# A change to a kernel

A Trainium2 kernel in raw Bass. Each change is traced through the code before it is run; then its result is given, and at the end why.

## The inputs

From the reference program:

~~~python
kernel_name = 'mk_xattn_ffn_d4_seqx_r4_f92e62'
~~~

The reference program's inputs, by name, type and shape:

~~~text
x: float32 [4, 1024, 256]
ctx_1024: float32 [4, 77, 256]
mask_1x1xSxS2_ik0: int32 [1, 1, 1024, 77]
L0_xattn_Wq: float32 [256, 256]
L0_xattn_bq: float32 [256]
L0_xattn_Wk: float32 [256, 256]
L0_xattn_bk: float32 [256]
L0_xattn_Wv: float32 [256, 256]
L0_xattn_bv: float32 [256]
L0_xattn_Wo: float32 [256, 256]
L0_xattn_bo: float32 [256]
L0_ffn_signatures_raw: float32 [64, 256]
L0_ffn_knot_values: float32 [8]
L0_ffn_temperature: float32 [1]
L0_ffn_compress_w1: float32 [256, 64]
L0_ffn_compress_b1: float32 [64]
L0_ffn_compress_w2: float32 [64, 2]
L0_ffn_compress_b2: float32 [2]
L0_ffn_spline_w1: float32 [64, 2, 16]
L0_ffn_spline_b1: float32 [64, 16]
L0_ffn_spline_w2: float32 [64, 16, 1]
L0_ffn_spline_b2: float32 [64, 1]
L0_ffn_directions: float32 [64, 256]
L0_ffn_norm_gamma: float32 [256]
L0_ffn_norm_beta: float32 [256]
L0_ffn_output_scale: float32 [1]
L1_xattn_Wq: float32 [256, 256]
L1_xattn_bq: float32 [256]
L1_xattn_Wk: float32 [256, 16]
L1_xattn_bk: float32 [16]
L1_xattn_Wv: float32 [256, 16]
L1_xattn_bv: float32 [16]
L1_xattn_Wo: float32 [256, 256]
L1_xattn_bo: float32 [256]
L1_ffn_router: float32 [256, 8]
L1_ffn_experts_gate: float32 [8, 256, 128]
L1_ffn_experts_up: float32 [8, 256, 128]
L1_ffn_experts_down: float32 [8, 128, 256]
L1_ffn_shared_gate: float32 [256, 256]
L1_ffn_shared_up: float32 [256, 256]
L1_ffn_shared_down: float32 [256, 256]
L2_xattn_w1_w: float32 [256, 256]
L2_xattn_w1_b: float32 [256]
L2_xattn_w2_w: float32 [256, 512]
L2_xattn_w2_b: float32 [256]
L2_ffn_group_centroids: float32 [8, 256]
L2_ffn_expert_centroids: float32 [32, 256]
L2_ffn_bias: float32 [32]
L2_ffn_wg: float32 [32, 256, 512]
L2_ffn_wu: float32 [32, 256, 512]
L2_ffn_wd: float32 [32, 512, 256]
L2_ffn_sg: float32 [256, 512]
L2_ffn_su: float32 [256, 512]
L2_ffn_sd: float32 [512, 256]
L3_xattn_w_out: float32 [256, 256]
L3_xattn_b_out: float32 [256]
L3_ffn_w1: float32 [1024, 256]
L3_ffn_conv_w: float32 [1024, 1, 3]
L3_ffn_conv_b: float32 [1024]
L3_ffn_w2: float32 [256, 1024]
~~~

## The kernel

This version passes the check below. Parts that the changes do not touch are left out, as marked.

~~~python
import concourse.bass as bass
from concourse import mybir
from contextlib import ExitStack
import numpy as np
f32 = mybir.dt.float32
bf16 = mybir.dt.bfloat16
i32 = mybir.dt.int32
u32 = mybir.dt.uint32
f32r = mybir.dt.float32r
ALU = mybir.AluOpType
ACT = mybir.ActivationFunctionType
AX = mybir.AxisListType.X
P = 128
B, S, D = 4, 1024, 256
KC = D // P
CTX, CTXP = 77, 80
H, DH = 16, 16
HH = H // 2
BLK = HH * CTXP // P
G = 2
TT = 4
TOK = TT * P
GT = G * TT
NT, NCL, TPC = 64, 8, 8
CH, GRID, KNOTS = 64, 16, 8
E1, DE = 8, 128
E2, G2, K2, HE = 32, 8, 4, 512
CAP = int(B * S / E2 * K2 * 1.25)
# ... lines 29 to 37 left out
NH = B * G
# ... lines 39 to 48 left out
class Sems:
    def __init__(self, nc, ctx):
        self.nc, self.ctx, self.all = nc, ctx, []
    def one(self, name):
        s = self.ctx.enter_context(self.nc.semaphore(name))
# ... lines 54 to 69 left out
def build(nc, a, out):
    top = ExitStack()
    with top:
        x1 = nc.dram_tensor("x_after_l2", (B, S, D), f32, kind="Internal").ap()
        buf = nc.dram_tensor("expert_in", (E2 * CAP, D), f32, kind="Internal").ap()
        oute = nc.dram_tensor("expert_out", (E2 * CAP, D), f32, kind="Internal").ap()
        slots = nc.dram_tensor("slots", (B * G, P, TT * K2), u32, kind="Internal").ap()
        gates = nc.dram_tensor("gates", (B * G, P, TT * K2), f32, kind="Internal").ap()
        def sbt(name, shape, dt=f32, ctx=top):
            return ctx.enter_context(nc.sbuf_tensor(name, shape, dt))
        GP = [top.enter_context(nc.psum_tensor(f"GP{g}", [P, 1024], f32)) for g in range(G)]
        SC = [top.enter_context(nc.psum_tensor(f"SC{g}", [P, 1024], f32)) for g in range(G)]
        ident = sbt("ident", [P, P])
        identb = sbt("identb", [P, P], bf16)
        onesf = sbt("onesf", [P, P])
        headof = sbt("headof", [P, HH])
        blockhead = sbt("blockhead", [P, BLK, HH])
        eps = sbt("eps", [P, 1])
        common = dict(nc=nc, a=a, sbt=sbt, GP=GP, SC=SC, ident=ident, identb=identb, onesf=onesf,
                      headof=headof, blockhead=blockhead, eps=eps, x1=x1, buf=buf, oute=oute,
                      slots=slots, gates=gates, out=out)
        scattered = [top.enter_context(nc.semaphore(f"scattered{g}")) for g in range(G)]
# ... lines 92 to 101 stand in the diff
    return ap.rearrange("p (j n) -> p j n", j=2)[:, :, 0:4 * CTXP].rearrange("p j (h k) -> p j h k", k=CTXP)[:, :, :, 0:CTX]
def heads(pr):
# ... lines 104 to 136 left out
def attention_pe(nc, pe, T, sm, n, queries, qwait, Kbd, Vbd, SC, GP, ident, identb, mask, between=None):
# ... lines 138 to 169 left out
def attention_dve(nc, dve, T, sm, n, link, SC, between=None):
    for slot in range(UNITS + 1):
        for g in range(G):
            u = slot
            if u < UNITS:
# ... lines 175 to 180 left out
                nc.vector.tensor_tensor(pr, src, bc_last(mx, CTX), ALU.subtract).then_inc(sm["shifted"][g], 1)
# ... lines 182 to 190 left out
def attention_act(nc, act, T, sm, n, GP, scale, between=None):
# ... lines 192 to 211 left out
def attention_pool(nc, pool, T, sm, n, between=None):
# ... lines 213 to 218 left out
        if between is not None:
            between(v)
# ... lines 221 to 226 stand in the diff
    w = {}
    w["raw"] = sb("raw", [P, sum(k * n for _, k, n in SPLIT_WEIGHTS)])
    at = 0
    for name, k, n in SPLIT_WEIGHTS:
        w[name] = w["raw"][:, at:at + k * n].rearrange("p (k n) -> p k n", k=k)
        at += k * n
# ... lines 233 to 236 left out
    w["before"] = sb("before", [P, P], bf16)
    w["onesb"] = sb("onesb", [P, P], bf16)
    return w
NXA = 5
# ... lines 241 to 247 left out
def attention_units():
    units, at, after = [], {}, {}
    for h in range(NH + 2):
        for layer, half in ((0, h), (1, h - 2)):
            if 0 <= half < NH:
                for u in range(UNITS):
                    at[(h + 1) * PERIOD + (EARLY if layer and half >= NH - 2 else layer * UNITS) + u] = len(units)
                    units.append((layer, half, u))
# ... lines 256 to 262 stand in the diff
            return sbt(name, shape, dt, ctx)
        def two(name, shape, dt=f32):
            return [sb(f"{name}_{g}", shape, dt) for g in range(G)]
        X = [sb(f"X{i}", [P, TT, D]) for i in range(NXA)]
        XN, XP = two("XN", [P, TT, D]), sb("XP", [P, TT, D])
        XT = sb("XT", [P, KC, TOK])
        QT, OT = two("QT", [P, KC, TOK]), two("OT", [P, KC, TOK])
# ... lines 270 to 274 left out
        router1, route2, iota32, count, ctxT, before, onesb = (W[n] for n in ("router1", "route2", "iota32", "count", "ctxT", "before", "onesb"))
# ... lines 276 to 306 left out
        HG = sb("HG", [P, TOK])
# ... lines 308 to 319 left out
        with pre:
# ... lines 321 to 323 left out
            raw, sgs, hi = (XN[0][0:NT, i, :] for i in range(3))
# ... lines 325 to 353 left out
            def _(sp):
# ... lines 355 to 365 left out
            def _(pool):
# ... lines 367 to 386 left out
            def _(dve):
# ... lines 388 to 409 left out
                nc.vector.tensor_tensor(sgs[:, :], raw[:, :], hi[:, :], ALU.add).then_inc(quant, 1)
# ... lines 411 to 424 left out
            def _(act):
# ... lines 426 to 430 left out
            def _(pe):
# ... lines 432 to 443 left out
        with rnd:
# ... lines 445 to 462 left out
            x_in, x_out = ([sm_all.one(f"t_{n}{i}") for i in range(NXA)] for n in ("x_in", "x_out"))
            xmidv = xmid.rearrange("b (g t p) d -> (b g) p t d", g=G, p=P)
# ... lines 465 to 469 left out
            with nc.Block() as block:
                @block.sync
                def _(sp):
                    def load(h):
                        if h >= NXA:
                            sp.wait_ge(x_out[h % NXA], 16 * (h // NXA))
                        sp.dma_start(X[h % NXA][:, :, :], xv[h]).then_inc(x_in[h % NXA], 16)
                    def context(b):
                        sp.wait_ge(k_psum, b)
                        sp.wait_ge(crep_ready, b)
# ... lines 480 to 486 stand in the diff
                        sp.dma_start(dst, src).then_inc(late_in, 16)
                    for e in range(NZERO):
                        sp.dma_start(buf[e * P * ZR * ZREP:(e + 1) * P * ZR * ZREP, :].rearrange("(p z r) n -> p z (r n)", p=P, r=ZR),
                                     bc_at(zeros[:, :], 1, ZREP))\
                            .then_inc(zero_in, 16)
                    for h in range(-1, NH + 3):
                        if h >= 0 and h % G == 0 and h // G + 1 < B:
                            context(h // G + 1)
                        if h >= 3:
                            store(h - 3)
# ... lines 497 to 503 stand in the diff
                    def normalise(n):
# ... lines 505 to 507 left out
                    def add_row(h, row, ready, done):
                        pool.wait_ge(ready, h + 1)
                        x = X[h % NXA][:, :, :]
                        nc.gpsimd.tensor_tensor(x, x, bc_at(row[:, :], 1, TT), add).then_inc(done, 1)
                    def add_spline(h):
# ... lines 513 to 515 left out
                        nc.gpsimd.tensor_tensor(x, x, XN[h % G][:, :, :], add).then_inc(x2_ready, 1)
# ... lines 517 to 564 left out
                def _(act):
                    def root(h, var, mv, sd, done):
                        act.wait_ge(var, h + 1)
                        nc.scalar.activation(sd[:, :], mv[:, :, 1], ACT.Sqrt, bias=eps[:, :]).then_inc(done, 1)
# ... lines 569 to 573 left out
                    def take_xt(h, ready, done):
                        act.wait_ge(ready, h + 1)
                        nc.scalar.activation(flat(XT), mid[:, :], ACT.Copy).then_inc(done, 1)
# ... lines 577 to 585 left out
                    def take_ot(n):
# ... lines 587 to 590 left out
                        nc.scalar.activation(OT[layer][:, u // TT, u % TT * P:(u % TT + 1) * P], unit_output(ptrans), ACT.Copy).then_inc(ot_ready, 1)
# ... lines 592 to 613 left out
                    def take_hidden(h):
                        act.wait_ge(hid_psum, h + 1)
                        nc.scalar.activation(HG[0:CH, :], wide[0:CH, TOK:2 * TOK], ACT.Gelu, bias=cb1c[:, :]).then_inc(hid_ready, 1)
# ... lines 617 to 676 left out
                def _(pe):
# ... lines 678 to 836 left out
                def _(dve):
# ... lines 838 to 947 left out
                    for h in range(-1, NH + 3):
                        p, c1, c2, c3, c = h + 1, h - 1, h - 2, h - 3, context_of(h)
                        for s in range(PERIOD):
# ... lines 951 to 969 left out
                            if s == 6 and p < NH:
                                if p >= G:
                                    dve.wait_ge(x_in[p % NXA], 16 * len(range(p % NXA + (NXA if p % NXA < G else 0), p + 1, NXA)))
# ... lines 973 to 1013 left out
NX = 4
NRING = 3
# ... lines 1016 to 1019 left out
def ff_steps():
    steps, gate_up, down, pending = [], {}, {}, []
    for h in range(NH + 2):
        for s in range(slots_of(h)):
# ... lines 1024 to 1026 left out
            elif s in range(5, 9) and h <= NH:
                step = ("C", h - 2, s - 5) if 0 <= h - 2 else None
# ... lines 1029 to 1034 left out
                if len(pending) > LAG_DOWN:
                    down[h, s] = pending.pop(0)
# ... lines 1037 to 1044 stand in the diff
CLOSES = [not (kind == "C" and e < FFN2 - 1 or kind == "A" and e == E1) for kind, h, e in STEPS]
TAKES = [sum(CLOSES[:q + 1]) for q in range(len(STEPS))]
# ... lines 1047 to 1050 left out
def step_of(kind, h, e):
    return STEPS.index((kind, h, e))
def ln_no(h, which):
    i = h // G
    return {1: max(1, 3 * i), 2: 3 * i + 2, 3: 3 * i + 4 - (i == LAST_I)}[which]
def split_no(h, which):
    i = h // G
    return max(1, 2 * i) if which == 1 else 2 * i + 3 - (i == LAST_I)
def ring_no(h, which):
    if which == 1:
        return h if h < 2 else 2 * h - 2
    return 2 * h + 3 if h < NH - 2 else 2 * h + 2 - (h - (NH - 2))
def ring_user(n):
    for h in range(NH):
# ... lines 1065 to 1071 stand in the diff
            return sbt("ff_" + name, shape, dt, ctx)
        def two(name, shape, dt=f32):
# ... lines 1074 to 1084 stand in the diff
        high, low = ({n: sb(f"{n}_{part}", [P, k, c], f32r) for n, k, c in SPLIT_WEIGHTS} for part in ("hi", "lo"))
        WS = (high, low)
        XTs = [[sb(f"XT{part}_{i}", [P, KC, TOK], f32r) for part in ("hi", "lo")] for i in range(NRING)]
        Hs = [[sb(f"H{part}_{i}", [P, TOK], f32r) for part in ("hi", "lo")] for i in range(2)]
        HF = two("HF", [P, TOK])
        X = two("X", [P, TT, D]) + T["X"]
        ctxN = sb("ctxN", [CTXP, D])
        w1_2, w2_2, router1, route2, b1_2c, b2_2r, bias2r, iota32, count, ctxT, before, onesb = (
            W[n] for n in ("w1_2", "w2_2", "router1", "route2", "b1_2c", "b2_2r", "bias2r", "iota32", "count", "ctxT", "before", "onesb"))
        m1 = two("m1", [P, TT])
        coef = two("coef", [P, TT, E1])
        prob = two("prob", [P, TT, E1])
        top8, idx8, idxf = two("top8", [P, TT, 8]), two("idx8", [P, TT, 8], u32), two("idxf", [P, TT, 8])
        ssq = two("ssq", [P, TT])
# ... lines 1099 to 1105 stand in the diff
        slot_in, slot_out = two("slot_in", [P, TT, K2], u32), two("slot_out", [P, TT, K2], u32)
        far, place = two("far", [P, TT, K2]), two("place", [P, TT, K2])
        xmidv, x1v = (v.rearrange("b (g t p) d -> (b g) p t d", g=G, p=P) for v in (xmid, x1))
        ctxTv = a["ctx_T"].rearrange("b (k p) n -> b p k n", p=P)
        rnd = ExitStack()
        with rnd:
            sm_all = Sems(nc, rnd)
            sm = {n: sm_all.pair("f_" + n) for n in (
                "var_ready", "sd_ready", "rstd_ready", "xn_ready", "xt_psum", "xt_ready", "xt_high", "xt_low", "q_psum", "q_ready",
# ... lines 1115 to 1117 left out
            split_high, vector_low, pool_low = (sm_all.one("f_" + n) for n in ("split_high", "vector_low", "pool_low"))
            gu_psum, silu_ready, h_mult, h_high, h_low, dn_psum, dn_taken, vchain, achain, ctx_in = (
                sm_all.one("f_" + n) for n in ("gu_psum", "silu_ready", "h_mult", "h_high", "h_low", "dn_psum", "dn_taken", "vchain", "achain", "ctx_in"))
            x_in, x_out = ([sm_all.one(f"f_{n}{i}") for i in range(NX)] for n in ("x_in", "x_out"))
            def nth(h):
                return h // G + 1
            with nc.Block() as block:
                @block.sync
                def _(sp):
                    for h in range(NX):
                        if h == G:
                            sp.wait_ge(vector_low, len(VECTOR_LOW))
                            sp.wait_ge(pool_low, len(POOL_LOW))
                        sp.dma_start(X[h][:, :, :], xmidv[h]).then_inc(x_in[h], 16)
# ... lines 1132 to 1134 left out
                    for h in range(NH + 2):
                        if h >= 3 and h - 3 < NH:
                            c = h - 3
                            sp.wait_ge(dn_taken, TAKES[step_of("C", c, FFN2 - 1)])
# ... lines 1139 to 1144 stand in the diff
                            g = c % G
                            sp.wait_ge(sm["slots_ready"][g], nth(c))
                            sp.dma_start(slots[c], slot_out[g][:, :, :].rearrange("p t k -> p (t k)")).then_inc(sm["stored"][g], 16)
                            sp.dma_start(gates[c], gk[g][:, :, :].rearrange("p t k -> p (t k)")).then_inc(sm["stored"][g], 16)
# ... lines 1149 to 1153 left out
                    sp.wait_ge(dn_taken, TAKES[step_of("C", c, FFN2 - 1)])
                    sp.dma_start(x1v[c], X[c % NX][:, :, :]).then_inc(x_out[c % NX], 16)
                    for i in range(NX):
                        sp.wait_ge(x_out[i], 16 * (NH // NX))
# ... lines 1158 to 1160 left out
                def _(pool):
                    def low_hidden(q):
                        hi, lo = Hs[q % 2]
                        pool.wait_ge(h_high, q + 1)
                        nc.gpsimd.tensor_tensor(lo[:, :], HF[q % 2][:, :], hi[:, :].bitcast(f32), ALU.subtract).then_inc(h_low, 1)
                    def add_bias(h):
                        g = h % G
                        pool.wait_ge(sm["xn_ready"][g], ln_no(h, 2))
                        x = X[h % NX][:, :, :]
                        nc.gpsimd.tensor_tensor(x, x, bc_at(b2_2r[:, :], 1, TT), ALU.add).then_inc(sm["x_bias"][g], 1)
                    def scatter(h, t, half):
# ... lines 1172 to 1174 left out
                        for k in range(half * (K2 // 2), (half + 1) * (K2 // 2)):
                            nc.gpsimd.indirect_dma_start(
# ... lines 1177 to 1189 stand in the diff
                            if s in range(0, 4) and 3 <= h <= NH + 1:
                                scatter(h - 3, s // 2 + 2, s % 2)
# ... lines 1192 to 1195 left out
                    for g in range(G):
                        pool.wait_ge(scattered[g], B * (16 * TT * K2))
                @block.scalar
                def _(act):
                    link = Chain(act, achain)
                    def root(h, which):
                        g = h % G
                        act.wait_ge(sm["var_ready"][g], ln_no(h, which))
                        nc.scalar.activation(T["sd"][g][:, :], T["mv"][g][:, :, 1], ACT.Sqrt, bias=eps[:, :]).then_inc(sm["sd_ready"][g], 1)
                    def apply(h, which):
                        g = h % G
                        act.wait_ge(sm["rstd_ready"][g], ln_no(h, which))
# ... lines 1208 to 1211 left out
                        if which == 2 and h + 1 < NH:
                            act.wait_ge(sm["xt_psum"][1 - g], ln_no(h + 1, 1))
                        if which == 3 and h >= 2:
                            act.wait_ge(scattered[g], (h // G) * (16 * TT * K2))
                        dst = T["XS"][g] if which == 3 else XN
                        for t in range(TT):
                            last = nc.scalar.activation(dst[:, t, :], X[h % NX][:, t, :], ACT.Identity, bias=T["nm"][g][:, t:t + 1],
                                                        scale=T["rstd"][g][:, t:t + 1])
                        last.then_inc(sm["xn_ready"][g], 1)
# ... lines 1221 to 1228 stand in the diff
                        nc.scalar.activation(T["XT"][g][:, :, :].rearrange("p k n -> p (k n)"), GP[1][:, :], ACT.Copy).then_inc(sm["xt_ready"][g], 1)
                    def high_xt(h, which):
                        g, n = h % G, ring_no(h, which)
                        act.wait_ge(sm["xt_ready"][g], ln_no(h, which))
                        if n >= NRING:
                            act.wait_ge(gu_psum, ring_user(n - NRING) + 1)
                        nc.scalar.activation(XTs[n % NRING][0][:, :, :], T["XT"][g][:, :, :], ACT.Copy).then_inc(sm["xt_high"][g], 1)
# ... lines 1236 to 1246 left out
                    def take_pt(h):
                        g = h % G
                        act.wait_ge(sm["pt_psum"][g], nth(h))
                        nc.scalar.activation(T["PT"][g][:, :], GP[1][0:CTXP, 0:TOK], ACT.Copy).then_inc(sm["pt_ready"][g], 1)
                    def take_ot(h):
                        g = h % G
                        act.wait_ge(sm["ot_psum"][g], nth(h))
                        nc.scalar.activation(OT[:, :, :].rearrange("p k n -> p (k n)"), GP[1][:, :], ACT.Copy).then_inc(sm["ot_ready"][g], 1)
# ... lines 1255 to 1269 left out
                        nc.scalar.activation(gk[g][:, :, :], gk[g][:, :, :], ACT.Exp).then_inc(sm["g_exp"][g], 1)
                    def silu(q):
# ... lines 1272 to 1279 stand in the diff
                        if q >= 2:
                            act.wait_ge(dn_psum, q - 1)
                        nc.scalar.activation(Hs[q % 2][0][:, :], HF[q % 2][:, :], ACT.Copy).then_inc(h_high, 1)
                    def split(names):
# ... lines 1284 to 1298 stand in the diff
                            if q is not None:
                                silu(q)
# ... lines 1301 to 1337 left out
                def _(pe):
                    def gate_up(q):
                        kind, h, e = STEPS[q]
                        which = 1 if kind == "A" else 3
                        x = XTs[ring_no(h, which) % NRING]
                        if e == 0:
                            pe.wait_ge(sm["xt_low"][h % G], split_no(h, which))
                        if q >= 2:
                            pe.wait_ge(h_mult, q - 1)
# ... lines 1347 to 1354 stand in the diff
                        elif e < E1:
                            gate, up, at = "wg1", "wu1", e
                        else:
                            gate, up, at = "wsg1", "wsu1", e - E1
                        for o, n in ((0, gate), (TOK, up)):
                            for k in range(KC):
                                last = three_products(nc, SC[q % 2][:, o:o + TOK], [w[n][:, k, at * P:(at + 1) * P] for w in WS],
                                                      [v[:, k, :] for v in x], k == 0, k == KC - 1)
                        last.then_inc(gu_psum, 1)
                    def down(q):
                        kind, h, e = STEPS[q]
                        name = "wd1" if kind == "A" else "wsd2"
                        pe.wait_ge(h_low, q + 1)
                        if q == 0:
                            pe.wait_ge(pool_low, POOL_LOW.index("wd1") + 1)
# ... lines 1370 to 1375 left out
                    def transpose_xn(h, which):
                        g = h % G
                        pe.wait_ge(sm["xn_ready"][g], ln_no(h, which))
# ... lines 1379 to 1383 left out
                    def router(h):
                        g = h % G
                        pe.wait_ge(sm["xt_ready"][g], ln_no(h, 1))
                        for t in range(TT):
                            for k in range(KC):
                                last = nc.tensor.matmul(GP[1][:, t * E1:(t + 1) * E1], T["XT"][g][:, k, t * P:(t + 1) * P], router1[:, k, :],
                                                        start=k == 0, stop=k == KC - 1)
                        last.then_inc(sm["r1_psum"][g], 1)
# ... lines 1392 to 1396 left out
                                last = nc.tensor.matmul(GP[1][:, c * TOK:(c + 1) * TOK], w1_2[:, k, c * P:(c + 1) * P], T["XT"][g][:, k, :],
                                                        start=k == 0, stop=k == KC - 1)
# ... lines 1399 to 1438 left out
                                last = nc.tensor.matmul(GP[1][:, t * n:(t + 1) * n], T["XT"][g][:, k, t * P:(t + 1) * P], route2[:, k, :],
                                                        start=k == 0, stop=k == KC - 1)
                        last.then_inc(sm["r2_psum"][g], 1)
                    def places(h):
# ... lines 1443 to 1448 left out
                                nc.tensor.matmul(o, onesb[:, :], Mh[g][:, i, :], start=False, stop=i == t - 1)
                        for t in range(TT):
# ... lines 1451 to 1463 stand in the diff
                                pe.wait_ge(sm["y_taken"][c % G], nth(c))
                                transpose_xn(c, 3)
                            if s == 2 and c >= 0:
                                route(c)
                            if s == 4 and 0 <= b < NH:
                                if c >= 0:
                                    pe.wait_ge(sm["r2_taken"][c % G], nth(c))
                                elif h < NH:
                                    pe.wait_ge(sm["r1_taken"][h % G], nth(h))
# ... lines 1473 to 1484 left out
                                project_out(b, (2, 3))
# ... lines 1486 to 1491 stand in the diff
                            if (h, s) in DOWN:
# ... lines 1493 to 1502 left out
                def _(dve):
                    link = Chain(dve, vchain)
                    tt, tsc, stt = nc.vector.tensor_tensor, nc.vector.tensor_scalar, nc.vector.scalar_tensor_tensor
                    def ln_stats(h, which):
                        g, x = h % G, X[h % NX]
                        if which == 1:
                            dve.wait_ge(x_in[h % NX], 16 * (h // NX + 1))
# ... lines 1510 to 1528 left out
                    def hidden(q):
                        dve.wait_ge(silu_ready, q + 1)
# ... lines 1531 to 1536 stand in the diff
                        dve.wait_ge(dn_psum, q + 1)
                        if kind == "A" and e < E1:
# ... lines 1539 to 1545 left out
                    def router_shift(h):
                        g = h % G
                        dve.wait_ge(sm["r1_psum"][g], nth(h))
                        nc.vector.tensor_copy(prob[g][:, :, :], GP[1][:, 0:TT * E1].rearrange("p (t e) -> p t e", e=E1)).then_inc(sm["r1_taken"][g], 1)
                        dve.wait_ge(sm["r1_taken"][g], nth(h))
                        link(nc.vector.reduce_max(m1[g][:, :], prob[g][:, :, :], AX))
                        tt(prob[g][:, :, :], prob[g][:, :, :], bc_last(m1[g][:, :], E1), ALU.subtract).then_inc(sm["sub_ready"][g], 1)
# ... lines 1553 to 1570 left out
                    def softmax_shift(h):
# ... lines 1572 to 1575 left out
                        tt(T["PR0"][g][:, 0:TT, 0:CTX], src, bc_last(T["mx"][g][:, 0:TT], CTX), ALU.subtract).then_inc(sm["shifted"][g], 1)
# ... lines 1577 to 1632 left out
                    def route_picks(h):
# ... lines 1634 to 1641 left out
                        tt(gk[g][:, :, :], top8[g][:, :, 0:K2], bc_last(top8[g][:, :, 0], K2), ALU.subtract).then_inc(sm["g_sub"][g], 1)
# ... lines 1643 to 1649 left out
                    def place_slots(h):
# ... lines 1651 to 1661 left out
                        if h >= 2:
                            dve.wait_ge(scattered[g], (h // G) * (16 * TT * K2))
# ... lines 1664 to 1672 left out
                    def low_xt(h, which):
                        g = h % G
                        hi, lo = XTs[ring_no(h, which) % NRING]
                        dve.wait_ge(sm["xt_high"][g], split_no(h, which))
                        tt(lo[:, :, :], T["XT"][g][:, :, :], hi[:, :, :].bitcast(f32), ALU.subtract).then_inc(sm["xt_low"][g], 1)
                    def low_weights(names):
                        for n in names:
                            dve.wait_ge(split_high, HIGH_ORDER.index(n) + 1)
                            tt(low[n][:, :, :], W[n], high[n][:, :, :].bitcast(f32), ALU.subtract).then_inc(vector_low, 1)
                    ln_stats(0, 1)
                    low_weights(VECTOR_LOW[0:1])
                    ln_rstd(0, 1)
                    low_weights(VECTOR_LOW[1:2])
# ... lines 1686 to 1693 stand in the diff
                            if s == 3 and 0 <= b < NH:
                                ln_rstd(b, 2)
# ... lines 1696 to 1708 left out
                                softmax_norm(b)
                            if s == 12 and 0 <= b < NH:
# ... lines 1711 to 1716 stand in the diff
                                route_groups(c)
                            if s == 4 and c >= 0:
# ... lines 1719 to 1737 left out
CC = CAP // NCH
def experts(nc, a, sbt, GP, SC, ident, identb, onesf, headof, blockhead, eps, x1, buf, oute, slots, gates, out):
    ctx = ExitStack()
    with ctx:
        def two(name, shape, dt=f32):
            return [sbt(f"{name}_{i}", shape, dt, ctx) for i in range(2)]
        NW = 3
# ... lines 1745 to 1748 left out
        SG, HF = two("SG", [P, CC]), two("HF", [P, CC])
# ... lines 1750 to 1758 left out
        with rnd:
            sa = Sems(nc, rnd)
            t_psum, x_high, x_low, gu_psum, s_ready, h_mult, h_high, h_made, dn_psum, dn_taken, w_high, w_split = (
# ... lines 1762 to 1764 left out
            with nc.Block() as block:
                @block.sync
                def _(sp):
                    def load(j):
# ... lines 1769 to 1772 left out
                        if j >= 2:
                            sp.wait_ge(w_split, NW * (j - 1))
# ... lines 1775 to 1790 left out
                def _(pe):
# ... lines 1792 to 1810 left out
                    for j in range(E2):
                        i = j % 2
                        pe.wait_ge(w_split, NW * j + 2)
# ... lines 1814 to 1828 left out
                    pe.wait_ge(w_split, NW * E2)
                    down(E2 - 1)
                @block.scalar
                def _(act):
                    def weights_high(j, n):
                        if n == 0:
                            act.wait_ge(w_in[j % 2], 16 * NW * (j // 2 + 1))
                        if n == 2 and j >= 2:
                            act.wait_ge(dn_psum, j - 1)
                        nc.scalar.activation(Wsp[j % 2][0][:, n, :], Wraw[j % 2][:, n, :], ACT.Copy).then_inc(w_high, 1)
# ... lines 1839 to 1842 left out
                    def hidden_high(q):
                        h, n = q % NU // NCH, q % NCH
                        act.wait_ge(h_mult, q + 1)
# ... lines 1846 to 1855 stand in the diff
                            act.wait_ge(gu_psum, q + 1)
                            if q >= 2:
                                act.wait_ge(h_mult, q - 1)
                            nc.scalar.activation(SG[u % 2][:, :], SC[u % 2][:, 0:CC], ACT.Silu).then_inc(s_ready, 1)
# ... lines 1860 to 1862 left out
                            if u == DOWN_AT and j + 1 < E2:
                                for n in range(NW):
                                    weights_high(j + 1, n)
                @block.vector
                def _(dve):
                    def weights_low(j, n):
                        dve.wait_ge(w_high, NW * j + n + 1)
                        nc.vector.tensor_tensor(Wsp[j % 2][1][:, n, :], Wraw[j % 2][:, n, :], Wsp[j % 2][0][:, n, :].bitcast(f32), ALU.subtract)\
                            .then_inc(w_split, 1)
                    def rows_low(j, k):
                        dve.wait_ge(x_high, KC * j + k + 1)
                        nc.vector.tensor_tensor(Xsp[j % 2][1][:, k, :], GP[k][:, 0:CAP], Xsp[j % 2][0][:, k, :].bitcast(f32), ALU.subtract)\
# ... lines 1875 to 1881 left out
                    def hidden_low(q):
                        h, n = q % NU // NCH, q % NCH
# ... lines 1884 to 1893 stand in the diff
                            dve.wait_ge(s_ready, q + 1)
                            if q >= 2:
                                dve.wait_ge(h_made, q - 1)
                            nc.vector.tensor_tensor(HF[u % 2][:, :], SG[u % 2][:, :], SC[u % 2][:, 512:512 + CC], ALU.mult).then_inc(h_mult, 1)
# ... lines 1898 to 1900 left out
                            if u == DOWN_AT:
                                if j + 1 < E2:
                                    for n in range(NW):
# ... lines 1904 to 1908 left out
def layer_3(nc, a, sbt, GP, SC, ident, identb, onesf, headof, blockhead, eps, x1, buf, oute, slots, gates, out):
# ... lines 1910 to 1914 left out
    with ctx:
        def sb(name, shape, dt=f32):
            return sbt(name, shape, dt, ctx)
        def two(name, shape, dt=f32):
            return [sb(f"{name}_{g}", shape, dt) for g in range(G)]
        T = {}
# ... lines 1921 to 1946 left out
        XQ = [[sb(f"XQ{part}_{g}", [P, KC, TOK], f32r) for part in ("hi", "lo")] for g in range(G)]
        X = [two(f"X3{i}", [P, TT, D]) for i in range(2)]
# ... lines 1949 to 1960 left out
        gathered = [ctx.enter_context(nc.semaphore(f"gathered{g}")) for g in range(G)]
# ... lines 1962 to 1974 left out
        with rnd:
# ... lines 1976 to 1985 left out
            with nc.Block() as block:
                @block.sync
                def _(sp):
# ... lines 1989 to 2006 left out
                    def tokens_of_batch(g, c):
                        if c >= 2:
                            sp.wait_ge(sm["x_out"][g], 16 * (c - 1))
# ... lines 2010 to 2049 left out
                def _(pool):
# ... lines 2051 to 2083 left out
                def _(act):
# ... lines 2085 to 2162 left out
                def _(pe):
# ... lines 2164 to 2166 left out
                                last = nc.tensor.transpose(GP[g][:, c * TOK + t * P:c * TOK + (t + 1) * P], T["XN"][g][:, t, c * P:(c + 1) * P], ident[:, :])
# ... lines 2168 to 2180 left out
                            last = nc.tensor.matmul(o, T["OT"][g][:, k, t * P:(t + 1) * P], wo3[:, k, :], start=False, stop=k == KC - 1)
# ... lines 2182 to 2264 left out
                def _(dve):
# ... lines 2266 to 2294 left out
                        link(nc.vector.tensor_reduce(am[g][:, :], T["XN"][g][:, :, :], AX, ALU.max, apply_absolute_value=True))
# ... lines 2296 to 2332 left out
                    for b in range(B):
# ... lines 2334 to 2361 left out
                        for g in range(G):
                            dve.wait_ge(sm["xq_high"][g], b + 1)
                            hi, lo = (v[:, :, :].rearrange("p k n -> p (k n)") for v in XQ[g])
# ... lines 2365 to 2437 left out
~~~

## The check

Each version is built for the chip and then run in the instruction-level simulator with its race detector on. The run must end, and the outputs must be finite and agree with the reference within bounds. A version can fail by a data race, a semaphore race, a deadlock, NaN or inf, wrong values, a read of memory that it has not written, or a refusal by the build. The simulator fills memory that was never written with NaN and refuses most reads of bytes that still belong to an earlier tile.

## Change 1, to the kernel above

~~~diff
--- before.py
+++ after.py
@@ -92,10 +92,10 @@
         xmid = nc.dram_tensor("x_after_l1_attention", (B, S, D), f32, kind="Internal").ap()
         both = ExitStack()
         with both:
-            late_in, zero_in = both.enter_context(nc.semaphore("late_in")), both.enter_context(nc.semaphore("zero_in"))
+            late_in, zero_in, last_out = (both.enter_context(nc.semaphore(n)) for n in ("late_in", "zero_in", "last_out"))
             W = shared_buffers(sbt, both)
-            attention_layers(W, late_in, zero_in, xmid, **common)
-            feed_forward_layers(W, scattered, late_in, zero_in, xmid, **common)
+            attention_layers(W, late_in, zero_in, last_out, xmid, **common)
+            feed_forward_layers(W, scattered, late_in, zero_in, last_out, xmid, **common)
         experts(**common)
         layer_3(**common)
 def four_heads(ap):
@@ -221,6 +221,7 @@
 ATTENTION_SEMS = ("shifted", "scores_ready", "pt_ready", "ot_psum", "pnorm", "ot_ready", "pt_psum", "probs", "rsum")
 SPLIT_WEIGHTS = (("wg1", KC, E1 * DE), ("wu1", KC, E1 * DE), ("wd1", E1 + KC, D), ("wsg1", KC, D), ("wsu1", KC, D),
                  ("wsg2", KC, HE), ("wsu2", KC, HE), ("wsd2", FFN2, D))
+SPLIT_AT = {name: sum(k * n for _, k, n in SPLIT_WEIGHTS[:i]) for i, (name, _, _) in enumerate(SPLIT_WEIGHTS)}
 def shared_buffers(sbt, ctx):
     def sb(name, shape, dt=f32):
         return sbt(name, shape, dt, ctx)
@@ -256,7 +257,7 @@
                 after[layer, half] = len(units)
     return units, at, after
 UNIT, UNIT_AT, AFTER = attention_units()
-def attention_layers(W, late_in, zero_in, xmid, nc, a, sbt, GP, SC, ident, identb, onesf, headof, blockhead, eps, x1, buf, oute, slots, gates, out):
+def attention_layers(W, late_in, zero_in, last_out, xmid, nc, a, sbt, GP, SC, ident, identb, onesf, headof, blockhead, eps, x1, buf, oute, slots, gates, out):
     ctx = ExitStack()
     with ctx:
         def sb(name, shape, dt=f32):
@@ -480,7 +481,7 @@
                         sp.dma_start(ctxT[:, :, 0:CTX], ctxTv[b]).then_inc(ctx_in, 16)
                     def store(h):
                         sp.wait_ge(x_done, h + 1)
-                        sp.dma_start(xmidv[h], X[h % NXA][:, :, :]).then_inc(x_out[h % NXA], 16)
+                        sp.dma_start(xmidv[h], X[h % NXA][:, :, :]).then_inc(x_out[h % NXA] if h < NH - 1 else last_out, 16)
                     for h in range(G, NXA):
                         load(h)
                     for dst, src in late_loads(a, W):
@@ -497,7 +498,7 @@
                             if h - 3 + NXA < NH:
                                 load(h - 3 + NXA)
                     for i in range(NXA):
-                        sp.wait_ge(x_out[i], 16 * len(range(i, NH, NXA)))
+                        sp.wait_ge(x_out[i], 16 * len(range(i, NH - 1, NXA)))
                 @block.gpsimd
                 def _(pool):
                     add, mult = ALU.add, ALU.mult
@@ -1037,8 +1038,8 @@
             elif pending:
                 down[h, s] = pending.pop(0)
     return steps, gate_up, down
-HIGH_ORDER = ("wg1", "wu1", "wd1", "wsu2", "wsd2", "wsg1", "wsu1", "wsg2")
-VECTOR_LOW = ("wg1", "wu1", "wsu2", "wsd2", "wsg1", "wsu1")
+HIGH_ORDER = ("wg1", "wu1", "wd1", "wsg1", "wsu1", "wsu2", "wsd2", "wsg2")
+VECTOR_LOW = ("wg1", "wu1", "wsg1", "wsu1", "wsu2", "wsd2")
 POOL_LOW = ("wd1", "wsg2")
 STEPS, GATE_UP, DOWN = ff_steps()
 OPENS = [not (kind == "C" and e > 0 or kind == "A" and e > E1) for kind, h, e in STEPS]
@@ -1065,7 +1066,7 @@
         for which in (1, 3):
             if ring_no(h, which) == n:
                 return step_of("A", h, E1 + KC - 1) if which == 1 else step_of("C", h, FFN2 - 1)
-def feed_forward_layers(W, scattered, late_in, zero_in, xmid, nc, a, sbt, GP, SC, ident, identb, onesf, headof, blockhead, eps, x1, buf, oute, slots, gates, out):
+def feed_forward_layers(W, scattered, late_in, zero_in, last_out, xmid, nc, a, sbt, GP, SC, ident, identb, onesf, headof, blockhead, eps, x1, buf, oute, slots, gates, out):
     ctx = ExitStack()
     with ctx:
         def sb(name, shape, dt=f32):
@@ -1074,11 +1075,12 @@
             return [sb(f"{name}_{g}", shape, dt) for g in range(G)]
         T = {}
         at = 0
-        for name, k, copies in (("XN", TT, 1), ("XS", TT, G), ("XT", KC, G), ("QT", KC, 1), ("OT", KC, 1), ("X", TT, NX - G)):
+        for name, k, copies in (("XS", TT, G), ("XT", KC, 1), ("QT", KC, 1), ("OT", KC, 1), ("X", TT, NX - G)):
             T[name] = [W["raw"][:, at + i * TT * D:at + (i + 1) * TT * D].rearrange("p (k n) -> p k n", k=k) for i in range(copies)]
             at += copies * TT * D
-        XN, QT, OT = (T[name][0] for name in ("XN", "QT", "OT"))
-        HG = [W["raw"][:, at + i * TOK:at + (i + 1) * TOK] for i in range(2)]
+        QT, OT = (T[name][0] for name in ("QT", "OT"))
+        XN, HG = sb("XN", [P, TT, D]), two("HG", [P, TOK])
+        T["XT"] = [sb("XT0", [P, KC, TOK])] + T["XT"]
         for name, shape in (("PR0", [P, TT, CTXP]), ("PT", [CTXP, TOK]), ("stats", [P, TT, 6]), ("mv", [P, TT, 2]), ("sd", [P, TT]),
                             ("rstd", [P, TT]), ("nw", [P, TT]), ("nm", [P, TT]), ("mx", [P, TT]), ("rs0", [P, TT])):
             T[name] = two(name, shape)
@@ -1099,7 +1101,9 @@
         rsc = two("rsc", [P, TT, G2 + E2])
         gm, gmb = two("gm", [P, TT, G2]), two("gmb", [P, TT, G2])
         eqg = two("eqg", [P, TT, G2, K2])
-        oh4, ohp = two("oh4", [P, TT, K2, E2]), two("ohp", [P, TT, K2, E2])
+        LATE = SPLIT_AT["wsu2"]
+        oh4, ohp = ([W["raw"][:, LATE + i * TT * K2 * E2:LATE + (i + 1) * TT * K2 * E2].rearrange("p (t k e) -> p t k e", t=TT, k=K2)
+                     for i in range(2 * j, 2 * j + 2)] for j in range(2))
         Mh = two("Mh", [P, TT, E2], bf16)
         Mf = two("Mf", [P, TT, E2])
         gk, keep, pos, slot = two("gk", [P, TT, K2]), two("keep", [P, TT, K2]), two("pos", [P, TT, K2]), two("slot", [P, TT, K2])
@@ -1139,6 +1143,8 @@
                             sp.dma_start(x1v[c], X[c % NX][:, :, :]).then_inc(x_out[c % NX], 16)
                             if c + NX < NH:
                                 sp.wait_ge(x_out[c % NX], 16 * (c // NX + 1))
+                                if c + NX == NH - 1:
+                                    sp.wait_ge(last_out, 16)
                                 sp.dma_start(X[c % NX][:, :, :], xmidv[c + NX]).then_inc(x_in[c % NX], 16)
                         if 2 <= h:
                             c = h - 2
@@ -1177,13 +1183,14 @@
                                 buf[:, :], bass.IndirectOffsetOnAxis(ap=slot_in[g][:, t, k:k + 1], axis=0),
                                 T["XS"][g][:, t, :], None, bounds_check=E2 * CAP - 1, oob_is_err=False)\
                                 .then_inc(scattered[g], 16)
+                    pool.wait_ge(sm["xt_low"][0], split_no(0, 1))
                     for n in POOL_LOW:
                         pool.wait_ge(split_high, HIGH_ORDER.index(n) + 1)
                         nc.gpsimd.tensor_tensor(low[n][:, :, :], W[n], high[n][:, :, :].bitcast(f32), ALU.subtract).then_inc(pool_low, 1)
                     pool.wait_ge(zero_in, 16 * NZERO)
                     for h in range(NH + 2):
                         for s in range(slots_of(h)):
-                            if (h, s) in GATE_UP:
+                            if (h, s) in GATE_UP and h <= NH:
                                 low_hidden(GATE_UP[h, s])
                             if s == 4 and 1 <= h <= NH:
                                 add_bias(h - 1)
@@ -1221,8 +1228,6 @@
                     def take_xt(h, which):
                         g = h % G
                         act.wait_ge(sm["xt_psum"][g], ln_no(h, which))
-                        if h == 1 and which == 1:
-                            act.wait_ge(pool_low, POOL_LOW.index("wd1") + 1)
                         before_it = split_no(h, 1) if which == 2 else split_no(h, 3) - 1 if which == 3 else split_no(h, 1) - 1
                         if before_it:
                             act.wait_ge(sm["xt_low"][g], before_it)
@@ -1272,8 +1277,6 @@
                         act.wait_ge(gu_psum, q + 1)
                         if q >= 2:
                             act.wait_ge(h_mult, q - 1)
-                        if q == 0:
-                            act.wait_ge(vector_low, VECTOR_LOW.index("wsd2") + 1)
                         nc.scalar.activation(HG[q % 2][:, :], SC[q % 2][:, 0:TOK], ACT.Silu).then_inc(silu_ready, 1)
                     def hidden_high(q):
                         act.wait_ge(h_mult, q + 1)
@@ -1284,15 +1287,13 @@
                         for n in names:
                             nc.scalar.activation(high[n][:, :, :], W[n], ACT.Copy).then_inc(split_high, 1)
                     act.wait_ge(late_in, 16 * len(late_loads(a, W)))
-                    split(("wg1", "wu1"))
+                    split(("wg1",))
                     root(0, 1)
-                    act.wait_ge(vector_low, VECTOR_LOW.index("wg1") + 1)
                     apply(0, 1)
-                    split(("wd1",))
-                    act.wait_ge(vector_low, VECTOR_LOW.index("wu1") + 1)
+                    split(("wu1",))
                     take_xt(0, 1)
                     high_xt(0, 1)
-                    split(("wsu2", "wsd2", "wsg1", "wsu1", "wsg2"))
+                    split(HIGH_ORDER[2:])
                     for h in range(NH + 2):
                         for s in range(slots_of(h)):
                             q = GATE_UP.get((h, s))
@@ -1347,8 +1348,9 @@
                         if q == 0:
                             pe.wait_ge(vector_low, VECTOR_LOW.index("wu1") + 1)
                         if q == E1:
+                            pe.wait_ge(vector_low, VECTOR_LOW.index("wsu1") + 1)
+                        if (kind, h, e) == ("C", 0, 0):
                             pe.wait_ge(vector_low, len(VECTOR_LOW))
-                        if (kind, h, e) == ("C", 0, 0):
                             pe.wait_ge(pool_low, len(POOL_LOW))
                         if kind == "C":
                             gate, up, at = "wsg2", "wsu2", e
@@ -1451,13 +1453,13 @@
                             last = nc.tensor.matmul(GP[1][:, TT * E2:(TT + 1) * E2], onesb[:, :], Mh[g][:, t, :], start=t == 0, stop=t == TT - 1)
                         last.then_inc(sm["pos_psum"][g], 1)
                     transpose_xn(0, 1)
-                    router(0)
-                    pe.wait_ge(sm["r1_taken"][0], 1)
                     for h in range(NH + 2):
                         b, c = h - 1, h - 2
                         for s in range(slots_of(h)):
                             if (h, s) in GATE_UP:
                                 gate_up(GATE_UP[h, s])
+                            if s == 0 and h == 0:
+                                router(0)
                             if s == 1 and c >= 0:
                                 if 1 <= h - 1 and h < NH:
                                     pe.wait_ge(sm["r1_taken"][h % G], nth(h))
@@ -1486,6 +1488,8 @@
                             if s == 12 and h + 1 < NH:
                                 if 0 <= b:
                                     pe.wait_ge(sm["y_taken"][b % G], nth(b))
+                                else:
+                                    pe.wait_ge(sm["r1_taken"][0], 1)
                                 transpose_xn(h + 1, 1)
                             if s == 13 and h + 1 < NH:
                                 router(h + 1)
@@ -1531,6 +1535,11 @@
                         if q >= 2:
                             dve.wait_ge(h_low, q - 1)
                         tt(HF[q % 2][:, :], HG[q % 2][:, :], SC[q % 2][:, TOK:2 * TOK], ALU.mult).then_inc(h_mult, 1)
+                    def low_hidden(q):
+                        hi, lo = Hs[q % 2]
+                        dve.wait_ge(h_high, q + 1)
+                        dve.wait_ge(h_low, q)
+                        tt(lo[:, :], HF[q % 2][:, :], hi[:, :].bitcast(f32), ALU.subtract).then_inc(h_low, 1)
                     def take(q):
                         kind, h, e = STEPS[q]
                         x = X[h % NX]
@@ -1686,8 +1695,6 @@
                     for g in range(G):
                         link(nc.vector.memset(T["PR0"][g][:, :, :], 0.0))
                     low_xt(0, 1)
-                    low_weights(VECTOR_LOW[2:])
-                    router_shift(0)
                     for h in range(NH + 2):
                         b, c = h - 1, h - 2
                         for s in range(slots_of(h)):
@@ -1711,6 +1718,12 @@
                                 add_y(b)
                             if (h, s) in GATE_UP:
                                 hidden(GATE_UP[h, s])
+                                if h == NH + 1:
+                                    low_hidden(GATE_UP[h, s])
+                            if h == 0 and 1 <= s <= 4:
+                                low_weights(VECTOR_LOW[s + 1:s + 2])
+                            if s == 0 and h == 0:
+                                router_shift(0)
                             if s == 0 and h < NH:
                                 router_gates(h)
                             if s == 3 and c >= 0:
@@ -1846,10 +1859,11 @@
                         if q >= 2 * NU and q % NU == 0:
                             act.wait_ge(dn_psum, q // NU - 1)
                         nc.scalar.activation(Hsp[q // NU % 2][0][:, h, n * CC:(n + 1) * CC], HF[q % 2][:, :], ACT.Copy).then_inc(h_high, 1)
+                    for n in range(2):
+                        weights_high(0, n)
                     for k in range(KC):
                         rows_high(0, k)
-                    for n in range(NW):
-                        weights_high(0, n)
+                    weights_high(0, 2)
                     for j in range(E2):
                         for u in range(NU):
                             q = j * NU + u
@@ -1884,10 +1898,11 @@
                         hi_, lo_ = (v[:, h, n * CC:(n + 1) * CC] for v in Hsp[q // NU % 2])
                         dve.wait_ge(h_high, q + 1)
                         nc.vector.tensor_tensor(lo_, HF[q % 2][:, :], hi_.bitcast(f32), ALU.subtract).then_inc(h_made, 1)
+                    for n in range(2):
+                        weights_low(0, n)
                     for k in range(KC):
                         rows_low(0, k)
-                    for n in range(NW):
-                        weights_low(0, n)
+                    weights_low(0, 2)
                     for j in range(E2):
                         for u in range(NU):
                             q = j * NU + u
~~~

### Trace

1. The diff, hunk by hunk.
- build: new semaphore last_out, handed to both layer functions.
- SPLIT_AT: element offsets of the weights inside W["raw"].
- Attention store: h = NH-1 increments last_out instead of x_out; the closing waits count only range(i, NH-1, NXA).
- HIGH_ORDER and VECTOR_LOW are reordered.
- Feed-forward buffers: XN, HG_0/1 and XT0 get their own SBUF; T["XT"][1] stays in raw; oh4/ohp move into raw at LATE.
- sp: last_out is awaited before the load of xmidv[NH-1].
- Pool: waits for xt_low[0] first; low_hidden only for h <= NH.
- ACT: waits on pool_low and vector_low removed; splits reordered.
- PE: waits of q == E1 and ("C", 0, 0) changed; router(0) moves to slot (0, 0); an r1_taken wait before transpose_xn(1, 1).
- DVE: low_hidden for h = NH+1; low_weights in slots 1 to 4; router_shift(0) in slot 0.
- experts: weights 0 and 1 go before the rows, on ACT and DVE.

2. Raw offsets in fp32 elements: wg1 0, wu1 2048, wd1 4096 (10*256 = 2560), wsg1 6656, wsu1 7168, wsg2 7680, wsu2 8704, wsd2 9728. HE/P = 4 for FFN2 gives 1024 more, so raw ends at 10752. oh4 is 2*512 from 8704, ohp 2*512 from 9728, ending at 10752: in bounds. Overlays: XS 0-2048, XT[1] 2048-3072, QT 3072-4096, OT 4096-5120, X[2] 5120-6144, X[3] 6144-7168.

3. Can oh4/ohp be written before wsu2/wsd2 are consumed? The DVE reads both in slots (0, 3) and (0, 4) after split_high, so ACT's reads also precede. The routing for c >= 0 starts at h = 2. Its interior is left out; the printed order puts it after the low parts.

4. XT[1] lies in wu1. take_xt(1, 1) no longer waits for pool_low, but waits xt_psum[1]. PE reaches transpose_xn(1, 1) after gate_up(0), which waited `VECTOR_LOW.index("wu1") + 1` = 2. That closes XT[1], and QT too. OT overlays wd1; PE's down(0) waits pool_low >= 1 before any ot_psum. X[2] and X[3] are loaded after sp's waits for all of vector_low (6) and pool_low (2). XN, HG and XT0 are outside raw, so the removed waits protected nothing there any more.

5. Weight counts. DVE takes VECTOR_LOW[s+1] for s = 1..4: wsg1, wsu1, wsu2, wsd2. q == 8 uses wsg1/wsu1 and waits for 4. The first C step waits for 6 and 2. HIGH_ORDER[2:] matches ACT's issue order. Pool waits xt_low[0] >= 1, made by low_xt(0, 1) from high_xt(0, 1), and neither waits for ACT's remaining splits: no cycle.
   sp's X[2] load now depends on DVE slot (0, 4). What sp loads in the omitted lines 1132-1134, and when PE needs it, cannot be seen.

6. router(0): PE runs gate_up(0), then waits xt_ready[0], so GP[1] has been read by ACT before it is rewritten. DVE runs hidden(0), then router_shift(0), then router_gates(0). Before transpose_xn(1, 1) rewrites GP[1], PE waits r1_taken[0] >= 1. That line closes the PSUM reuse.

7. low_hidden on two engines: does h_low have unordered increments? DVE waits h_low >= q before incrementing to q+1, so Pool's last increment comes first. HF was written by DVE; h_high >= q+1 follows h_mult, so the same-engine read is also fenced. A cycle needs hidden_high(q), which waits dn_psum >= q-1, to depend on DVE work later in that slot. LAG_DOWN and ACT's slot lines are left out; with a lag of one or two, down(q-2) is already issuable. This stays a minor risk.

8. The xmid contents: NH = 8. Store 7 increments last_out; c = 3 gives c + NX = 7, where sp waits last_out >= 16 before reading xmidv[7]. The DRAM read-after-write is closed. Closing counts for i = 0..4: range(i, 7, 5) gives 2, 2, 1, 1, 1; x_out[2] receives only store 2. The counts agree.

9. But store 7 also reads SBUF: X[7 % 5] = attention X[2]. Nothing in attention now waits for that read to end. Who owns those bytes next? Attention's ctx allocates X0 to X4 first, 4096 B each, so X2 is base+8192 to base+12288. The context then closes and feed-forward allocates from the same base, if allocations stack as the context managers suggest. Its order is XN (4096), HG_0 and HG_1 (2048 each), XT0 (4096): XT0 is base+8192 to base+12288, exactly X2.

10. The first writer of XT0 is take_xt(0, 1) on ACT: `activation(T["XT"][g]...)`. Its waits are xt_psum[0], behind xn_ready[0], rstd_ready and x_in[0]. None is last_out. The sole last_out wait is sp's at c = 3, much later. An end of block orders engines, but no printed line awaits this DMA.

11. Could queue order serve? The X[0] load is issued by sp after store 7, on the same HWDGE row, both with 128 partitions. The Trainium skill's DMA page says that on one queue of one engine a completed later descriptor implies that an earlier one has finished reading. Since take_xt follows x_in[0] >= 16, the read of X2 would physically be over. The same page names the completion semaphore as the ordering a kernel author has and says completion is not FIFO per issuing engine. Whether the race detector grants the read-side order is not shown. If it does not, the write to XT0 against store 7's source read has no edge.

12. Step 9 depends on the allocator. If it placed tensors otherwise, the freed 20 KiB would still be given to feed-forward, whose high weights are written by ACT's first split with only late_in awaited, and late_in was queued before store 7. Another placement is therefore no safer.

13. Space: XN, HG and XT0 add 12 KiB, oh4/ohp give back 8 KiB. Net growth is 4 KiB; the total cannot be formed.

14. experts: ACT issues weights 0 and 1, rows, weight 2; DVE follows the same order. w_high reaches 1, 2, 3 in order of n, and PE's w_split >= 2 means weights 0 and 1. Row waits use x_high separately. GP is read by rows_low before later use as earlier. Nothing breaks.

15. Weighing: the reordered weights, overlays, router and h_low close. The open place is store 7's read of attention X2, whose semaphore is awaited only at c = 3 while XT0 is written near the start. Only read-side queue order protects it, and a detector that goes by semaphores would report it on every schedule. The unseen slot order behind DVE's low_hidden is a smaller risk. The forecast is a data race, with real room for a pass through the queue order.

Verdict before the run: it fails with a data race (chance of passing: 42 in 100).

### Result

The version passed the check. It also gave the right result on a Trainium2 chip.

## Why change 1 passed

A near version deadlocked:

~~~text
DeadlockException: Deadlock detected!
simulate(): machine quiescent with 60 timeline(s) still parked — deadlock:
  core 0 I-10196: parked on SemWait { wait: SyncWait { sync_type: semaphore, id: 189, ant_name: Some("f_h_mult"), wait_mode: sem_ge_imm, wait_value: Some(1), wait_reg: None }, receive_overhead_ns: 29 }
  core 0 I-14037: parked on SemWait { wait: SyncWait { sync_type: semaphore, id: 190, ant_name: Some("f_silu_ready"), wait_mode: sem_ge_imm, wait_value: Some(1), wait_reg: None }, receive_overhead_ns: 7 }
~~~

From that version to this one:

~~~diff
--- before.py
+++ after.py
@@ -1278,6 +1278,4 @@
                         if q >= 2:
                             act.wait_ge(h_mult, q - 1)
-                        if q == 0:
-                            act.wait_ge(vector_low, VECTOR_LOW.index("wsd2") + 1)
                         nc.scalar.activation(HG[q % 2][:, :], SC[q % 2][:, 0:TOK], ACT.Silu).then_inc(silu_ready, 1)
                     def hidden_high(q):
~~~

The easiest place to break is the guard on `silu(0)`. In the kernel before the change, HG lay in `W["raw"]` at elements 9216 to 10240, over parts of wsu2 (8704 to 9728) and wsd2 (9728 to 10752). ACT therefore had to await `VECTOR_LOW.index("wsd2") + 1`. DVE issued all of `low_weights(VECTOR_LOW[2:])` before its loop, so the wait could be met.

Now HG is `two("HG", [P, TOK])`, and DVE makes the last four low parts in slots 1 to 4 of h = 0, behind `hidden(0)`. The near version kept the wait, which asks for 6. DVE has made only 2 when `hidden(0)` stops at `dve.wait_ge(silu_ready, q + 1)`, and ACT cannot issue the Silu that would raise it. I-14037, parked on `f_silu_ready` for 1, is likely that DVE wait. I-10196 waits for `f_h_mult` of 1, which only `hidden(0)` supplies; its engine is not named.

Removing the two lines breaks the cycle. HG needs no guard now. oh4 and ohp took over wsu2 and wsd2, but DVE waits for `split_high` and makes both low parts in slots 3 and 4 of h = 0, and the printed routing calls for c >= 0 start at h = 2. The rule comes from the code: a wait must not need work queued behind what it blocks.

The trace in hindsight. Step 15 is where the forecast left the evidence. Step 11 had rightly found an order for store 7's read of attention X2: the X[0] load follows on sp's queue, `take_xt(0, 1)` runs behind `x_in[0]`, and the Trainium skill's DMA page says a later descriptor's completion on one queue of an engine implies that the earlier one has finished reading. Step 11 left open whether the detector grants that order; step 15 assumed a detector that ignores it. The pass refutes the predicted report, though it does not show whether the detector grants that order or whether the buffers lie elsewhere; step 9's placement rested on an assumed stack.

Step 12 is also false as argued: it gives no placement of the high weights over X2, so "no safer" does not follow.

Step 4 rightly saw that HG had left raw, but no step set the removed `VECTOR_LOW.index("wsd2") + 1` against the new DVE order. Step 5 looked for a cycle only through Pool. The printed `if h == 0 and 1 <= s <= 4:` after `hidden(GATE_UP[h, s])` showed that the removal was required.

To carry over. When work is moved from before a loop into its slots, check each wait on that work's semaphore for a cycle through what the same engine now issues first. When the wait is removed, name the overlay it protected and where both buffers lie now.
